# A change to a kernel

A Trainium2 kernel in raw Bass. Each change is traced through the code before it is run; then its result is given, and at the end why.

## The inputs

From the reference program:

~~~python
kernel_name = 'mk_decoder_preln_d1_seqx_r2_5d5f21'
~~~

The reference program's inputs, by name, type and shape:

~~~text
x: float32 [2, 1024, 512]
ctx_1024: float32 [2, 2048, 512]
L0_attn_qkv_w: float32 [1536, 512]
L0_attn_qkv_b: float32 [1536]
L0_attn_out_w: float32 [512, 512]
L0_attn_out_b: float32 [512]
L0_xattn_Wq: float32 [512, 512]
L0_xattn_bq: float32 [512]
L0_xattn_Wk: float32 [512, 512]
L0_xattn_bk: float32 [512]
L0_xattn_Wv: float32 [512, 512]
L0_xattn_bv: float32 [512]
L0_ffn_w_gate: int32 [1536, 512]
L0_ffn_w_up: int32 [1536, 512]
L0_ffn_w_down: int32 [512, 1536]
~~~

## The kernel

This version passes the check below. Parts that the changes do not touch are left out, as marked.

~~~python
from contextlib import ExitStack
import concourse.bass as bass
from concourse import mybir
F32 = mybir.dt.float32
F32R = mybir.dt.float32r
I32 = mybir.dt.int32
ALU = mybir.AluOpType
ACT = mybir.ActivationFunctionType
AX = mybir.AxisListType
P = 128
NB = 2
T = 2048
D = 512
DK = D // P
SEQ = 512
ST = SEQ // P
NT = T // P
HG = 4
HPG = 4
DH = 32
H = HG * HPG
HALO = 8
WIN = P + 2 * HALO
# ... lines 24 to 31 left out
LN_EPS = 1e-5
NORM_EPS = 1e-6
# ... lines 34 to 40 stand in the diff
SRING = 20
FIRST = 12
# ... lines 43 to 46 left out
def value_parts(s, n):
    if s == NS - 1:
        return {7: (0,), 8: (1, 2), 9: (3,)}.get(n, ())
# ... lines 50 to 52 left out
def ring_uses():
# ... lines 54 to 57 left out
    yield from (("kt", 0, 0), ("qt", 0, 0), ("kt", 0, 1), ("qt", 0, 1), ("bq",), ("bk",))
    for s in range(NS):
        more = s + 1 < NS
# ... lines 61 to 102 left out
class Ring:
    def __init__(self, sem, work):
        self.work, self.order = work, list(ring_uses())
        self.nth = {key: n for n, key in enumerate(self.order)}
        self.filled, self.act_freed, self.dve_freed, self.sc_copied, self.m_done = (
            sem(n) for n in ("filled", "act_freed", "dve_freed", "sc_copied", "m_done"))
# ... lines 109 to 111 left out
    def bank(self, key):
        return self.work[:, self.nth[key] % NR, :]
    def wait_filled(self, eng, key):
        eng.wait_ge(self.filled, sum(k[0] not in ("len", "c", "mt") for k in self.order[:self.nth[key] + 1]))
    def wait_freed(self, eng, key):
        n = self.nth[key]
        eng.wait_ge(self.freed_by[n], sum(f is self.freed_by[n] for f in self.freed_by[:n + 1]))
    def wait_last(self, eng, n):
        self.wait_freed(eng, [key for m, key in enumerate(self.order) if m % NR == n][-1])
# ... lines 121 to 129 left out
class Plan:
    def __init__(self, nc, at):
        self.nc, self.at = nc, at
    def put(self, name, shape, dt=F32):
        n = 4
        for d in shape[1:]:
            n *= d
        n += -n % 32
        where, self.at = self.at, self.at + n
        return self.nc.alloc_sbuf_tensor_at(name, shape, dt, offset=where)
    def skip(self, n):
        self.at += n
# ... lines 142 to 145 left out
def decoder_layer(nc, x, ctx_n, ctx_t, wqkv_t, qkv_b, wo_t, out_b, wq_t, bq, wk_t, bk, wv, bv,
# ... lines 147 to 150 left out
    with ExitStack() as ctx:
        def sb(scope, name, shape, dt=F32):
            return scope.enter_context(nc.sbuf_tensor(name, shape, dt))
        def sem(name):
            return ctx.enter_context(nc.semaphore(name))
        score = ctx.enter_context(nc.psum_tensor("score", [P, 4, 512], F32))
        work = ctx.enter_context(nc.psum_tensor("work", [P, 4, 512], F32))
# ... lines 158 to 163 left out
        at = nc.sbuf_base + -nc.sbuf_base % 32
        links = {n: sem(n) for n in ("exp_done", "pv_done", "o_copied", "x1_stored", "qp_stored", "cb_done")}
        ffn = ffn_programs(nc, at, sem, score, work, ident, mhalf, wait_pad,
                           wg_t, wu_t, wd_t, x2_dram, out)
        cross = cross_programs(nc, at, sem, score, work, ident, q_const, small, ring, links,
                               ctx_n, ctx_t, wv, bv, x1_dram, qp_dram, x2_dram, ffn)
        attention_phase(nc, ctx, Plan(nc, at), sem, score, ident, mhalf, wait_pad, q_const, work, ring, links,
                        x, wqkv_t, qkv_b, wo_t, out_b, wq_t, bq, wk_t, bk, x1_dram, qp_dram, cross)
def attention_phase(nc, ctx, plan, sem, score, ident, mhalf, wait_pad, q_const, work, ring, links,
                    x, wqkv_t, qkv_b, wo_t, out_b, wq_t, bq, wk_t, bk, x1_dram, qp_dram, cross):
    sb = plan.put
# ... lines 175 to 179 left out
    xt_h = sb("xt_h", [P, DK, SEQ], F32R)
    xt_l = sb("xt_l", [P, DK, SEQ], F32R)
    x_in = sb("x_in", [P, 3, D])
    qkb_row = sb("qkb_row", [P, 2, PC])
# ... lines 184 to 193 stand in the diff
    rsum = sb("rsum", [P, SEQ])
    o_sc = sb("o_sc", [P, SEQ])
    over_wo = Plan(nc, plan.at)
# ... lines 197 to 207 stand in the diff
    wqb_row = sb("wqb_row", [P, D])
    ob_row = sb("ob_row", [P, D])
    xn = sb("xn", [P, 2, D])
    over_xs = Plan(nc, plan.at)
    xs = sb("xs", [P, ST, D])
# ... lines 213 to 219 stand in the diff
    ss = sb("ss", [P, NH])
    ru = sb("ru", [P, NH])
    rnrm = sb("rnrm", [P, NH])
    stats1 = sb("stats1", [P, ST, 6])
    cols = Plan(nc, plan.at).put("cols", [P, 3, DK])
# ... lines 225 to 236 left out
    q_h = over_ot.put("wq_h", [P, DK, D], F32R)
    q_l = over_ot.put("wq_l", [P, DK, D], F32R)
    wide = over_sums.put("wide", [P, 2, DK, P])
    wide_at = over_x2t.at
    k_h = over_x2t.put("wk_h", [P, DK, D], F32R)
    k_l = over_x2t.put("wk_l", [P, DK, D], F32R)
    over_k = Plan(nc, wide_at)
# ... lines 244 to 251 left out
    ob_landed = sem("ob_landed")
    set_hi = sem("set_hi")
# ... lines 254 to 260 stand in the diff
    qkv_b_v = qkv_b.rearrange("(r n) -> r n", r=2)
    wqkv_v = wqkv_t.rearrange("(k p) (g n) -> p g k n", p=P, g=2)
# ... lines 263 to 265 left out
    parts = pieces_of[0] + [bias_of[0], (raw_q[:], q_h[:], q_l[:], w_landed[0], 16),
                            (raw_k[:], k_h[:], k_l[:], w_landed[1], 16)]
    parts += pieces_of[1] + [bias_of[1], (raw_o[:], wo_h[:], wo_l[:], w_landed[2], 16)]
    KEYS, WQ, WK, SECOND, VALUES, WO = DK, DK + 1, DK + 2, DK + 3, 2 * DK + 3, 2 * DK + 4
    scb, o_bank, r_bank = score[:, 0:2, :], score[:, 2, :], score[:, 3, :]
    nth, bank, wait_filled, wait_freed = ring.nth, ring.bank, ring.wait_filled, ring.wait_freed
    filled, act_freed, dve_freed = ring.filled, ring.act_freed, ring.dve_freed
# ... lines 273 to 282 left out
    def group(s, g):
        return s * HG + g
    def pieces(k):
        half = SEQ // 2
        return (slice(0, half), slice(half, SEQ)) if k == NS * HG - 1 else (slice(0, SEQ),)
# ... lines 288 to 295 left out
    ss_done = sem("ss_done")
    nw_done = sem("newton_done")
# ... lines 298 to 303 stand in the diff
    pv_done = links["pv_done"]
    o_copied = links["o_copied"]
# ... lines 306 to 311 left out
    x1_stored = links["x1_stored"]
    qp_stored = links["qp_stored"]
# ... lines 314 to 319 stand in the diff
        def _(sp):
            def next_tile(k):
                sp.wait_ge(xn_done, nth_norm[(1, (k - 3) // ST, (k - 3) % ST)] + 1)
                sp.wait_ge(xin_landed[k % 3], 16 * (k // 3))
                sp.dma_start(x_in[:, k % 3, :], x_v[k // ST][:, k % ST, :]).then_inc(xin_landed[k % 3], 16)
            def store(s):
                wait_freed(sp, ("o", s, ST - 1))
                sp.dma_start(x1_v[s], xs[:]).then_inc(x1_stored, 16)
# ... lines 328 to 333 stand in the diff
                sp.dma_start(raw[:, 0, k, :], wqkv_v[:, 0, k, :]).then_inc(wqkv_landed[0][k], 16)
            sp.dma_start(qkb_row[:], qkv_b_v[:, 0:PC].partition_broadcast(P)).then_inc(qkb_landed, 16)
            next_tile(3)
# ... lines 337 to 348 left out
            for k in range(4, ST + 3):
# ... lines 350 to 361 stand in the diff
                    wait_freed(sp, ("qk", s, 1, ST - 1))
                    cross.load_q(sp, 0)
# ... lines 364 to 369 stand in the diff
                    sp.wait_ge(xs_landed, 16 * s)
                    sp.dma_start(xs[:], x_v[s]).then_inc(xs_landed, 16)
            cross.load_ct(sp, 5)
            sp.wait_ge(pv_done, NS * UN)
# ... lines 374 to 376 left out
            cross.load_ct(sp, 6)
            store(NS - 1)
            for n in range(7, LEAD // 2 + 2):
                cross.load_ct(sp, n)
# ... lines 381 to 385 left out
        def _(pool):
            PL = nc.gpsimd
            def constants(pool):
                PL.memset(mhalf[:], -0.5).then_inc(consts, 1)
# ... lines 390 to 405 stand in the diff
            def root1(s, t):
                k = s * ST + t
                pool.wait_ge(ve1_done, k + 1)
                PL.tensor_tensor(rstd1[:, t:t + 1], ve1[:, t:t + 1], mhalf[:, 0:1], ALU.pow).then_inc(pw1_done, 1)
                pool.wait_ge(pw1_done, k + 1)
                PL.tensor_scalar(nb1[:, t:t + 1], mv1[:, t, 0:1], rstd1[:, t:t + 1], -1.0, ALU.mult, ALU.mult)\
                    .then_inc(rstd1_done, 1)
            def root2(s, t):
# ... lines 414 to 417 left out
                PL.tensor_tensor(rstd2[:, t:t + 1], ve2[:, t:t + 1], mhalf[:, 0:1], ALU.pow).then_inc(pw2_done, 1)
                pool.wait_ge(pw2_done, k + 1)
                PL.tensor_scalar(nb2[:, t:t + 1], mv2[:, t, 0:1], rstd2[:, t:t + 1], -1.0, ALU.mult, ALU.mult)\
# ... lines 421 to 427 left out
            def mask(s, n):
                lo, w, c0 = window(n % ST)
                pool.wait_ge(exp_done, s * UN + n + 1)
                PL.tensor_tensor(probs[:, n % 2, :, 0:w], probs[:, n % 2, :, 0:w],
                                 band[:, c0:c0 + w].unsqueeze(1).to_broadcast([P, HPG, w]),
                                 ALU.mult).then_inc(p_ready, 1)
            def out_scale(k):
                for n, c in enumerate(pieces(k)):
                    pool.wait_ge(rs_done, 2 * k + 2 if len(pieces(k)) == 1 else 2 * k + n + 1)
                    if n == 0:
                        pool.wait_ge(o_copied, 2 * k + 2)
                    PL.tensor_tensor(o_sc[:, c], o_sc[:, c], rsum[:, c], ALU.mult).then_inc(os_done, 1)
            def out_lo(k):
                for n, c in enumerate(pieces(k)):
                    pool.wait_ge(ot_hi, k + n + 1)
                    PL.tensor_tensor(ot_l[:, k % HG, c], o_sc[:, c], ot_h[:, k % HG, c].bitcast(F32),
                                     ALU.subtract).then_inc(ot_lo, 1)
            def out_bias(s, t):
                pool.wait_ge(xs_landed, 16 * s + 16)
                PL.tensor_tensor(xs[:, t, :], xs[:, t, :], ob_row[:], ALU.add).then_inc(xb_done, 1)
            constants(pool)
            for t in range(ST):
# ... lines 450 to 464 stand in the diff
                        out_bias(s - 1, 2 * n - 3)
# ... lines 466 to 469 left out
                    if n in (2, 3, 4, 5) and more:
# ... lines 471 to 484 stand in the diff
            for t in range(ST):
# ... lines 486 to 490 left out
        def _(act):
            A = nc.scalar
            def part_hi(n):
                src, hi, _, landed, count = parts[n]
                act.wait_ge(landed, count)
                A.copy(hi, src).then_inc(set_hi, 1)
            def product_hi(m):
                act.wait_ge(prod_ready, m + 1)
                A.copy(wp_h[:, m, :], score[:, m, :]).then_inc(prod_hi, 1)
# ... lines 500 to 506 left out
            def norm2(s, t):
                key = (2, s, t)
                act.wait_ge(rstd2_done, s * ST + t + 1)
                free_buffer(key)
                A.activation(xn_of(key), xs[:, t, :], ACT.Identity, bias=nb2[:, t:t + 1],
                             scale=rstd2[:, t:t + 1]).then_inc(xn_done, 1)
# ... lines 513 to 520 left out
            def turned(kind, s, t, dst, done):
                wait_filled(act, (kind, s, t))
                A.copy(dst[:, :, P * t:P * t + P], bank((kind, s, t)).rearrange("p (k c) -> p k c", k=DK))\
                    .then_inc(done, 1)
            def squares(s, p, t):
# ... lines 526 to 528 left out
                A.activation(sq[:].rearrange("p (g n) -> p g n", g=2), qk[:, :, t, :], ACT.Square).then_inc(sq_done, 1)
            def v_tile(s, p, t):
                key = ("v", s, p, t)
                wait_filled(act, key)
# ... lines 533 to 543 stand in the diff
                act.wait_ge(s_ready, u + 1)
                if u >= 2:
                    act.wait_ge(pv_done, u - 1)
                A.activation(probs[:, n % 2].rearrange("p (a h) w -> p a h w", a=2)[:, :, :, 0:w],
                             scb[:, :, 0:2 * WIN].rearrange("p a (h w) -> p a h w", h=2)[:, :, :, 0:w],
                             ACT.Exp).then_inc(exp_done, 1)
            def copy_out(k):
# ... lines 551 to 553 left out
                A.copy(rsum[:], r_bank).then_inc(o_copied, 1)
                A.copy(o_sc[:], o_bank).then_inc(o_copied, 1)
            def out_hi(k):
                for n, c in enumerate(pieces(k)):
                    act.wait_ge(os_done, k + n + 1)
                    A.copy(ot_h[:, k % HG, c], o_sc[:, c]).then_inc(ot_hi, 1)
            def query(s, m):
# ... lines 561 to 564 left out
                A.activation(xs[:, m, :], bank(key), ACT.Identity, bias=bqp[:, m:m + 1]).then_inc(act_freed, 1)
# ... lines 566 to 590 left out
            v_tile(0, 0, 3)
            product_hi(1)
# ... lines 593 to 617 stand in the diff
                            v_tile(s, 1, m)
# ... lines 619 to 631 stand in the diff
                    else:
                        if more:
# ... lines 634 to 640 stand in the diff
                            cross.act_ct(act, (n - FIRST + 2) // 2)
                        for j in context_parts(s, n):
# ... lines 643 to 647 left out
                    if n in (7, 8, 9) and s:
                        norm2(s - 1, n - 7)
                    if s == NS - 1 and FIRST - 2 <= n < FIRST:
                        wait_filled(act, ("v", s, 1, ST - 1))
                        cross.act_query(act, 0, n - FIRST + 2)
# ... lines 653 to 665 stand in the diff
            cross.act_ct(act, 3)
            cross.act_scores(act, 4)
            out_hi(group(s, 3))
# ... lines 669 to 671 left out
            norm2(s, 0)
            norm2(s, 1)
# ... lines 674 to 677 left out
            norm2(s, 2)
            turned("y", s, 1, x2t_h, y_hi)
            cross.act_scores(act, 9)
            norm2(s, 3)
# ... lines 682 to 708 left out
        def _(dve):
# ... lines 710 to 733 left out
            def turned(kind, s, t, hi, lo, hi_done):
                dve.wait_ge(hi_done, s * ST + t + 1)
                V.tensor_tensor(lo[:, :, P * t:P * t + P], bank((kind, s, t)).rearrange("p (k c) -> p k c", k=DK),
                                hi[:, :, P * t:P * t + P].bitcast(F32), ALU.subtract).then_inc(dve_freed, 1)
            def product_lo(m):
                dve.wait_ge(prod_hi, m + 1)
                V.tensor_tensor(wp_l[:, m, :], score[:, m, :], wp_h[:, m, :].bitcast(F32),
                                ALU.subtract).then_inc(prod_lo, 1)
            def part_lo(n):
                src, hi, lo, _, _ = parts[n]
                dve.wait_ge(set_hi, n + 1)
                V.tensor_tensor(lo, src, hi.bitcast(F32), ALU.subtract).then_inc(set_lo, 1)
            def qk_tile(s, p, t):
                key = ("qk", s, p, t)
                wait_filled(dve, key)
                V.tensor_tensor(qk[:, :, t, :], bank(key).rearrange("p (g n) -> p g n", g=2),
                                qkb_row[:, p, :].rearrange("p (g n) -> p g n", g=2), ALU.add).then_inc(dve_freed, 1)
# ... lines 751 to 755 left out
            def lengths(s, p):
# ... lines 757 to 764 left out
                V.tensor_scalar(ry.bitcast(I32), ry.bitcast(I32), -1.0, float(0x5F3759DF),
                                ALU.mult, ALU.add).then_inc(nw_done, 1)
                c = 2
                for _ in range(3):
                    dve.wait_ge(nw_done, k * NCHAIN + c)
                    V.scalar_tensor_tensor(ru[:], ry, -0.5, ss[:], ALU.mult, ALU.mult).then_inc(nw_done, 1)
                    dve.wait_ge(nw_done, k * NCHAIN + c + 1)
                    V.tensor_tensor(ru[:], ru[:], ry, ALU.mult).then_inc(nw_done, 1)
                    dve.wait_ge(nw_done, k * NCHAIN + c + 2)
                    V.scalar_tensor_tensor(ry, ru[:], 1.5, ry, ALU.add, ALU.mult).then_inc(nw_done, 1)
# ... lines 775 to 777 left out
                V.tensor_tensor(ry, ss[:], ry, ALU.mult).then_inc(len_done, 1)
# ... lines 779 to 781 left out
                if k:
                    dve.wait_ge(qk_done, 2 * k)
# ... lines 784 to 798 stand in the diff
                V.reciprocal(rsum[:, c], rsum[:, c]).then_inc(rs_done, 1)
            def residual(s, t):
# ... lines 801 to 803 left out
                V.tensor_tensor(xs[:, t, :], bank(key), xs[:, t, :], ALU.add).then_inc(dve_freed, 1)
                wait_freed(dve, key)
            def constant(s, t):
                wait_filled(dve, ("y", s, t))
                tile = xn_of((2, s, t))
                V.scalar_tensor_tensor(tile, tile, 1.0, wqb_row[:], ALU.mult, ALU.mult,
# ... lines 810 to 841 left out
            V.tensor_copy(wqb_row[:], bank(("wqb",))).then_inc(dve_freed, 1)
# ... lines 843 to 847 left out
            dve.wait_ge(consts, CONSTS)
# ... lines 849 to 851 left out
            for s in range(NS):
                more = s + 1 < NS
                for n in range(UN):
                    t = n % ST
                    if n == 0:
                        heads_lo(s, 1)
                        if not s:
                            wait_filled(dve, ("bq",))
                            V.tensor_copy(bqp[:], bank(("bq",))[:, 0:DK]).then_inc(dve_freed, 1)
                            wait_filled(dve, ("bk",))
                            V.tensor_copy(bqbk[:], bank(("bk",))[:, 0:1]).then_inc(dve_freed, 1)
                    if n == 6:
                        if not s:
                            wait_filled(dve, ("ob",))
                            dve.wait_ge(ob_landed, 16)
                            V.tensor_tensor(ob_row[:], bank(("ob",)), ob_row[:], ALU.add).then_inc(dve_freed, 1)
# ... lines 868 to 880 left out
                    elif n < 8:
# ... lines 882 to 885 left out
                    elif n < 12 and more:
# ... lines 887 to 900 stand in the diff
                        if more:
# ... lines 902 to 967 left out
        def _(pe):
            PE = nc.tensor
# ... lines 970 to 995 left out
            def heads(s, g):
                pe.wait_ge(qk_done, group(s, g) + 1)
                for kind, off in (("kt", P), ("qt", 0)):
                    out = take((kind, s, g))
                    for t in range(ST):
                        last = PE.transpose(out[:, P * t:P * t + P], qk[:, g % 2, t, off:off + P], ident[:])
                    last.then_inc(filled, 1)
# ... lines 1003 to 1007 left out
            def bias_columns():
                out = take(("bq",))
                pe.wait_ge(wide_ready, 1)
                for m in range(DK):
                    for e in range(DK):
                        last = PE.matmul(out[:, m:m + 1], raw_k[:, e, P * m:P * m + P], cols[:, 0, e:e + 1],
# ... lines 1014 to 1016 left out
                for e in range(DK):
                    last = PE.matmul(out[:, 0:1], wide[:, 0, e, :], cols[:, 0, e:e + 1],
                                     start=e == 0, stop=e == DK - 1)
                last.then_inc(filled, 1)
            def bias_row(key, n, w_h, w_l):
                out = take(key)
                for e in range(DK):
                    last = three(PE, out, wide_h[n][:, e, :], wide_l[n][:, e, :], w_h[:, e, :], w_l[:, e, :],
                                 e == 0, e == DK - 1)
                last.then_inc(filled, 1)
            def scores(s, n):
# ... lines 1028 to 1045 stand in the diff
                lo, w, c0 = window(i)
                k = group(s, g)
                wait_freed(pe, ("v", s, g // 2, i))
                pe.wait_ge(p_ready, s * UN + n + 1)
                if i == 0 and k:
                    pe.wait_ge(o_copied, 2 * k)
                for h in range(HPG):
                    r = slice(DH * h, DH * h + DH)
                    PE.matmul(o_bank[r, lo:lo + w], v[:, g, i, DH * h:DH * h + DH],
                              probs[:, n % 2, h, 0:w], start=i == 0, stop=i == ST - 1, skip_group_check=True)
                for h in range(HPG):
                    r = slice(DH * h, DH * h + DH)
                    last = PE.matmul(r_bank[r, lo:lo + w], ones[:], probs[:, n % 2, h, 0:w],
                                     start=i == 0, stop=i == ST - 1, skip_group_check=True)
                last.then_inc(pv_done, 1)
# ... lines 1061 to 1075 left out
            pe.wait_ge(consts, CONSTS)
# ... lines 1077 to 1086 left out
            bias_row(("wqb",), 0, q_h, q_l)
# ... lines 1088 to 1090 left out
            pe.wait_ge(set_lo, WK + 1)
            product(0)
# ... lines 1093 to 1111 stand in the diff
                            bias_row(("ob",), 1, wo_h, wo_l)
                        heads(s, 2)
                    if n == 14 and more:
                        heads(s + 1, 0)
# ... lines 1116 to 1121 left out
                    elif n < 8:
# ... lines 1123 to 1128 left out
                    elif n < 12:
# ... lines 1130 to 1135 left out
                    else:
                        if more:
                            project_v(s + 1, 0, t)
                        for m in query_parts(s, n):
                            project_query(s - 1, m)
# ... lines 1141 to 1153 stand in the diff
            project_out(s, 1)
            cross.pe_scores(pe, 7)
# ... lines 1156 to 1179 left out
        self.load_q, self.load_ct, self.load_cn, self.sync, self.pool = (
            programs[n] for n in ("load_q", "load_ct", "load_cn", "sync", "pool"))
# ... lines 1182 to 1188 left out
def cross_programs(nc, at, sem, score, work, ident, q_const, small, ring, links,
                   ctx_n, ctx_t, wv, bv, x1_dram, qp_dram, x2_dram, ffn):
    def put(name, offset, shape, dt=F32):
        return Plan(nc, at + offset).put(name, shape, dt)
    q_h = [put("x_q0_h", 0, [P, DK, SEQ], F32R), put("x_q1_h", 127488, [P, DK, SEQ], F32R)]
    q_l = [put("x_q0_l", 8192, [P, DK, SEQ], F32R), put("x_q1_l", 135680, [P, DK, SEQ], F32R)]
# ... lines 1195 to 1289 left out
    def load_ct(sp, n):
        if n >= 2:
            sp.wait_ge(ct_lo, n - 1)
        sp.dma_start(ct_raw[:, n % 2].rearrange("p k c -> p (k c)"), ctx_t[n // NP // (NS // NB), n % NP])\
            .then_inc(ct_landed[n % 2], 16)
# ... lines 1295 to 1369 left out
    A = nc.scalar
    def act_query(act, g, h):
# ... lines 1372 to 1375 left out
        A.copy(q_h[g % 2][:, c, :], q_raw[min(g, 1)][:, c, :]).then_inc(q_hi, 1)
    def act_ct(act, n):
# ... lines 1378 to 1380 left out
        A.copy(ct_h[:, n % 2], ct_raw[:, n % 2]).then_inc(ct_hi, 1)
    def act_cn(act, m):
# ... lines 1383 to 1385 left out
        A.copy(cn_h[:, m % 2], cn_raw[:, m % 2]).then_inc(cn_hi, 1)
    def act_wv(act, h):
        act.wait_ge(wv_landed, 16)
        A.copy(wv_h[:, 2 * h:2 * h + 2, :], wv_raw[:, 2 * h:2 * h + 2, :]).then_inc(wv_hi, 1)
    def act_scores(act, j):
        act.wait_ge(sc_ready, j + 1)
        A.copy(s_at(j), s_bank(j)).then_inc(sc_copied, 1)
    def act_probs(act, j):
# ... lines 1394 to 1397 left out
        A.activation(pr[:, j % 2, :], s_at(j), ACT.Exp).then_inc(e_done, 1)
# ... lines 1399 to 1401 left out
        A.copy(pt_h[:, j % 2, :], pr[:, j % 2, :]).then_inc(pth_done, 1)
    def act_out(act, g, d):
# ... lines 1404 to 1411 left out
        A.copy(ot_h[:, d, :], score[:, d, :]).then_inc(oth_done, 1)
# ... lines 1413 to 1445 left out
    V = nc.vector
    def dve_query(dve, g, h):
        dve.wait_ge(q_hi, 2 * g + h + 1)
        c = slice(2 * h, 2 * h + 2)
        V.tensor_tensor(q_l[g % 2][:, c, :], q_raw[min(g, 1)][:, c, :], q_h[g % 2][:, c, :].bitcast(F32),
                        ALU.subtract).then_inc(q_lo, 1)
    def dve_ct(dve, n):
        dve.wait_ge(ct_hi, n + 1)
        V.tensor_tensor(ct_l[:, n % 2], ct_raw[:, n % 2], ct_h[:, n % 2].bitcast(F32), ALU.subtract).then_inc(ct_lo, 1)
    def dve_cn(dve, m):
        dve.wait_ge(cn_hi, m + 1)
        V.tensor_tensor(cn_l[:, m % 2], cn_raw[:, m % 2], cn_h[:, m % 2].bitcast(F32), ALU.subtract).then_inc(cn_lo, 1)
    def dve_wv(dve, h):
        c = slice(2 * h, 2 * h + 2)
        dve.wait_ge(wv_hi, h + 1)
        V.tensor_tensor(wv_l[:, c, :], wv_raw[:, c, :], wv_h[:, c, :].bitcast(F32), ALU.subtract).then_inc(wv_lo, 1)
# ... lines 1462 to 1472 left out
    def dve_shift(dve, g):
        dve.wait_ge(mt_ready, g + 1)
        bank = ring.bank(("mt",)) if not g else work[:, shift_bank(g), :]
        V.reduce_max(mxr[:], bank.rearrange("p (t c) -> p t c", t=ST), AX.X).then_inc(m_done, 1)
        dve.wait_ge(m_done, g + 1)
        qc = q_const[:, ST * g:ST * g + ST]
        V.scalar_tensor_tensor(negm[:], mxr[:], -1.0, qc, ALU.mult, ALU.subtract).then_inc(negm_done, 1)
# ... lines 1480 to 1502 left out
    def dve_out(dve, g, d):
        dve.wait_ge(oth_done, DK * g + d + 1)
        V.tensor_tensor(ot_l[:, d, :], score[:, d, :], ot_h[:, d, :].bitcast(F32), ALU.subtract).then_inc(otl_done, 1)
# ... lines 1506 to 1564 left out
    PE = nc.tensor
# ... lines 1566 to 1613 left out
    def pe_weighted(pe, j):
# ... lines 1615 to 1618 left out
        for d in range(DK):
            if not j:
                if d == 0:
                    pe.wait_ge(exp_done, NS * UN)
                if d == 2:
                    pe.wait_ge(o_copied, 2 * NS * HG)
# ... lines 1625 to 1736 left out
def ffn_programs(nc, at, sem, score, work, ident, mhalf, wait_pad, wg_t, wu_t, wd_t, x2_dram, out):
    def put(name, offset, shape, dt=F32):
        return Plan(nc, at + offset).put(name, shape, dt)
# ... lines 1740 to 1805 left out
    W_AT = (0, 2, 1, 3, 4, 5, 6)
    W_PIECE = (1, 2, 1, 2, 2, 2, 3)
    def bank(key):
        if key[0] == "p" and key[3] == 2:
            key = key[:3] + (0,)
        return banks[bank_of[key]]
# ... lines 1812 to 1886 left out
    PL = nc.gpsimd
# ... lines 1888 to 1892 left out
    def pool_tokens(pool, s, n):
        half1, half2 = xn[:, 0:ST], xn[:, ST:TH]
        if n == 0:
# ... lines 1896 to 1898 left out
            PL.tensor_tensor(tn[:, 0], half2[:, :, 0:HK], half1[:, :, 0:HK], ALU.subtract).then_inc(tn_done, 1)
        elif n == 1:
            pool.wait_ge(tn_done, 4 * s + 1)
            PL.tensor_tensor(tn[:, 1], half2[:, :, HK:D], tn[:, 0], ALU.subtract).then_inc(tn_done, 1)
        elif n == 2:
            PL.tensor_tensor(half2[:, :, 0:HK], half2[:, :, HK:D], half2[:, :, 0:HK], ALU.subtract).then_inc(tn_done, 1)
        else:
            pool.wait_ge(tn_done, 4 * s + 2)
            PL.tensor_tensor(tn[:, 2], tn[:, 1], half1[:, :, HK:D], ALU.subtract).then_inc(tn_done, 1)
    def pool_weights(pool, n, i):
# ... lines 1909 to 1913 left out
        if i == 0:
# ... lines 1915 to 1917 left out
            PL.tensor_tensor(place(2), blk(1, 0), blk(1, 1), ALU.add).then_inc(wsum_done, 1)
        elif i == 1:
            PL.tensor_tensor(place(1), blk(0, 0), blk(1, 0), ALU.subtract).then_inc(wsum_done, 1)
        elif i == 2:
            pool.wait_ge(wsum_done, 4 * n + 1)
            PL.tensor_tensor(place(0), place(2), blk(0, 0), ALU.subtract).then_inc(wsum_done, 1)
        else:
            pool.wait_ge(wsum_done, 4 * n + 3)
            PL.tensor_tensor(place(3), blk(0, 1), place(0), ALU.subtract).then_inc(wsum_done, 1)
    def pool_hidden(pool, it, q):
        pool.wait_ge(hidh_done, 4 * it + hidden_order(it).index(q) + 1)
        PL.tensor_tensor(hid[:, q, 1, :], g[:, q, :], hid[:, q, 0, :].bitcast(F32), ALU.subtract).then_inc(hidl_done, 1)
# ... lines 1930 to 1944 left out
    A = nc.scalar
    def act_float(act, n):
        it, m = n // 2, n % 2
        act.wait_ge(w_staged[m], 16 * it + 16)
        A.copy(stage[:, m], stage[:, m].bitcast(I32)).then_inc(w_float, 1)
    def act_weights(act, n, piece):
        m = n % 2
        if piece == 0:
# ... lines 1953 to 1957 left out
            A.copy(w_parts(n, 0)[0], raw_parts(m)[0]).then_inc(w_hi, 1)
        elif piece == 1:
            act.wait_ge(wsum_done, 4 * n + 4)
            A.copy(w_parts(n, 0)[1], wsum[:]).then_inc(w_hi, 1)
        else:
            A.copy(w_parts(n, 0)[2], raw_parts(m)[1]).then_inc(w_hi, 1)
    def act_turned(act, s, j):
        for k in range(2):
            wait_pe(act, "x", s, j, k)
            A.copy(xt[j][0][:, k, :], bank(("x", s, j, k))).then_inc(xt_hi, 1)
    def act_first(act, it, m):
# ... lines 1969 to 1971 left out
        A.copy(m1[:], bank(("p", it, m, 0))).then_inc(m1_done, 1)
    def act_silu(act, it, q):
# ... lines 1974 to 1980 left out
        A.activation(g[:, q, :], src, ACT.Silu, scale=WSCALE).then_inc(silu_done, 1)
    def act_hidden(act, it, q):
# ... lines 1983 to 1985 left out
        A.copy(hid[:, q, 0, :], g[:, q, :]).then_inc(hidh_done, 1)
    def act_down(act, it):
# ... lines 1988 to 1992 left out
        A.copy(wd_part(it, 0), wd_raw[:]).then_inc(wd_hi, 1)
# ... lines 1994 to 2037 left out
    V = nc.vector
# ... lines 2039 to 2056 left out
    def dve_weights(dve, n, piece):
        hi, lo = w_parts(n, 0)[piece], w_parts(n, 1)[piece]
        dve.wait_ge(w_hi, 3 * n + piece + 1)
        src = wsum[:] if piece == 1 else raw_parts(n % 2)[piece // 2]
        V.tensor_tensor(lo, src, hi.bitcast(F32), ALU.subtract).then_inc(w_lo, 1)
# ... lines 2062 to 2066 left out
    def dve_u2(dve, it, m):
        wait_pe(dve, "p", it, m, 1)
        dve.wait_ge(m1_done, 2 * it + m + 1)
        V.tensor_tensor(U2, bank(("p", it, m, 1)), m1[:], ALU.add).then_inc(sums_done, 1)
    def dve_u3(dve, it, m):
# ... lines 2072 to 2075 left out
        V.tensor_tensor(U3, bank(("p", it, m, 3)), U2, ALU.add).then_inc(sums_done, 1)
    def dve_u4(dve, it, m):
        wait_pe(dve, "p", it, m, 4)
        V.tensor_tensor(U4, bank(("p", it, m, 4)), U2, ALU.add).then_inc(sums_done, 1)
        dve.wait_ge(sums_done, sums_count(it, m, 2))
        V.tensor_tensor(C22, bank(("p", it, m, 4)), U3, ALU.add).then_inc(sums_done, 1)
# ... lines 2082 to 2188 left out
    PE = nc.tensor
# ... lines 2190 to 2209 left out
    def product(pe, it, m, j):
# ... lines 2211 to 2218 left out
        at = W_AT[j]
# ... lines 2220 to 2227 left out
    def down(pe, it, n):
# ... lines 2229 to 2233 left out
        tiles = (0, 3) if t < ST else (2, 1)
# ... lines 2235 to 2347 left out
~~~

## The check

Each version is built for the chip and then run in the instruction-level simulator with its race detector on. The run must end, and the outputs must be finite and agree with the reference within bounds. A version can fail by a data race, a semaphore race, a deadlock, NaN or inf, wrong values, a read of memory that it has not written, or a refusal by the build. The simulator fills memory that was never written with NaN and refuses most reads of bytes that still belong to an earlier tile.

## Change 1, to the kernel above

~~~diff
--- before.py
+++ after.py
@@ -34,7 +34,7 @@
 WSCALE = 1.0 / 127.0
 NS = 2 * NB
 UN = HG * ST
-LATE = (7, 15)
+MOVED = 3 * 4 * 16
 NCHAIN = 11
 NR = 4
 LEAD = 20
@@ -184,10 +184,8 @@
     qk = sb("qk", [P, 2, ST, 2 * P])
     v = sb("v", [P, HG, ST, P])
     over = Plan(nc, plan.at)
-    qbd_h = sb("qbd_h", [P, 2, 2, SEQ], F32R)
-    qbd_l = sb("qbd_l", [P, 2, 2, SEQ], F32R)
-    kt_h = sb("kt_h", [P, 2, SEQ], F32R)
-    kt_l = sb("kt_l", [P, 2, SEQ], F32R)
+    stack = sb("stack", [P, HPG, 2, SEQ], F32R)
+    heads_even = sb("heads_even", [P, 4, SEQ], F32R)
     probs = sb("probs", [P, 2, HPG, WIN])
     sq = sb("sq", [P, PC])
     over_sums = Plan(nc, plan.at)
@@ -197,11 +195,13 @@
     wo_h = sb("wo_h", [P, DK, D], F32R)
     wo_l = sb("wo_l", [P, DK, D], F32R)
     over_ot = Plan(nc, plan.at)
+    heads_ot = Plan(nc, plan.at).put("heads_ot", [P, 2 * HG, SEQ], F32R)
     ot_h = sb("ot_h", [P, HG, SEQ], F32R)
     ot_l = sb("ot_l", [P, HG, SEQ], F32R)
     wp_h = sb("wp_h", [P, DK, D], F32R)
     wp_l = sb("wp_l", [P, DK, D], F32R)
     over_x2t = Plan(nc, plan.at)
+    heads_x2t = Plan(nc, plan.at).put("heads_x2t", [P, 2 * DK, SEQ], F32R)
     x2t_h = sb("x2t_h", [P, DK, SEQ], F32R)
     x2t_l = sb("x2t_l", [P, DK, SEQ], F32R)
     over_rows = Plan(nc, plan.at)
@@ -213,7 +213,6 @@
     bqp = sb("bqp", [P, DK])
     bqbk = sb("bqbk", [P, 1])
     ones = sb("ones", [P, DH])
-    hmask = sb("hmask", [P, 2])
     band = sb("band", [P, WIN])
     NH = 2 * ST * 2 * HPG
     NU = 2 * 2 * HPG
@@ -254,7 +253,7 @@
     set_lo = sem("set_lo")
     wide_ready = sem("wide_ready")
     consts = sem("consts")
-    CONSTS = 8 + HPG
+    CONSTS = 7
     prod_ready = sem("prod_ready")
     prod_hi = sem("prod_hi")
     prod_lo = sem("prod_lo")
@@ -298,6 +297,7 @@
     len_done = sem("len_done")
     qk_done = sem("qk_done")
     kq_hi = sem("kq_hi")
+    stacked = [sem(f"stacked{b}") for b in range(2)]
     s_ready = sem("s_ready")
     exp_done = links["exp_done"]
     p_ready = sem("p_ready")
@@ -314,6 +314,8 @@
     def window(i):
         lo, hi = max(0, P * i - HALO), min(SEQ, P * i + P + HALO)
         return lo, hi - lo, lo - (P * i - HALO)
+    def turned_heads(g):
+        return {1: (heads_x2t, (2, 3, 4, 5)), 3: (heads_ot, (2, 3, 6, 7))}.get(g, (heads_even, (0, 1, 2, 3)))
     x1_v = x1_dram.rearrange("(s t p) d -> s p t d", t=ST, p=P)
     with nc.Block() as block:
         @block.sync
@@ -328,6 +330,19 @@
             def store_q(s):
                 wait_freed(sp, ("z", s, DK - 1))
                 sp.dma_start(qp_dram[s], xs[:]).then_inc(qp_stored, 16)
+            def stack_heads(s, g, b):
+                k = group(s, g)
+                if b == 0:
+                    wait_freed(sp, ("qt", s, g))
+                if k:
+                    sp.wait_ge(s_ready, ST * (k - 1) + 3 + b)
+                c = slice(SEQ // 2 + HALO, SEQ) if b else slice(0, SEQ // 2 + HALO)
+                parts_of, (k_h, k_l, q_h, q_l) = turned_heads(g)
+                for h in range(HPG):
+                    r = slice(DH * h, DH * h + DH)
+                    for i, (of_k, of_q) in enumerate(((k_h, q_h), (k_l, q_h), (k_h, q_l))):
+                        sp.dma_start(stack[DH * i:DH * i + DH, h, :, c].bitcast(F32),
+                                     parts_of[r, of_k:of_q + 1:of_q - of_k, c].bitcast(F32)).then_inc(stacked[b], 16)
             for t in range(3):
                 sp.dma_start(x_in[:, t, :], x_v[0][:, t, :]).then_inc(xin_landed[t], 16)
             for k in range(DK):
@@ -350,12 +365,21 @@
                 next_tile(k)
             wait_filled(sp, ("wqb",))
             sp.dma_start(ob_row[:], out_b.partition_broadcast(P)).then_inc(ob_landed, 16)
+            for b in range(2):
+                stack_heads(0, 0, b)
             for s in range(NS):
-                for k in range(ST * (s + 1) + 3, min(ST * (s + 2) + 3, ST * NS)):
+                for b in range(2):
+                    stack_heads(s, 1, b)
+                tiles = range(ST * (s + 1) + 3, min(ST * (s + 2) + 3, ST * NS))
+                for k in tiles[:3]:
                     next_tile(k)
                 if not s:
                     sp.wait_ge(set_lo, WO + 1)
                     sp.dma_start(xs[:], x_v[0]).then_inc(xs_landed, 16)
+                stack_heads(s, 2, 0)
+                for k in tiles[3:]:
+                    next_tile(k)
+                stack_heads(s, 2, 1)
                 if s:
                     store(s - 1)
                 if s == NS - 1:
@@ -364,6 +388,11 @@
                     wait_filled(sp, ("qt", s, 3))
                     for n in range(5):
                         cross.load_ct(sp, n)
+                for b in range(2):
+                    stack_heads(s, 3, b)
+                if s + 1 < NS:
+                    for b in range(2):
+                        stack_heads(s + 1, 0, b)
                 if s:
                     store_q(s - 1)
                     sp.wait_ge(qp_stored, 16 * s)
@@ -390,16 +419,12 @@
                 PL.memset(ident[:], 0.0).then_inc(consts, 1)
                 PL.memset(band[:], 1.0).then_inc(consts, 1)
                 PL.memset(ones[:], 1.0).then_inc(consts, 1)
-                PL.memset(hmask[:], 0.0).then_inc(consts, 1)
-                pool.wait_ge(consts, 5)
-                for h in range(HPG):
-                    PL.memset(hmask[DH * h:DH * h + DH, h % 2:h % 2 + 1], 1.0).then_inc(consts, 1)
-                pool.wait_ge(consts, 5 + HPG)
+                pool.wait_ge(consts, 4)
                 PL.affine_select(out=ident[:], in_=ident[:], compare_op=ALU.not_equal, fill=1.0,
                                  base=0, pattern=[[-1, P]], channel_multiplier=1).then_inc(consts, 1)
                 PL.affine_select(out=band[:], in_=band[:], compare_op=ALU.is_ge, fill=0.0,
                                  base=0, pattern=[[1, WIN]], channel_multiplier=-1).then_inc(consts, 1)
-                pool.wait_ge(consts, 7 + HPG)
+                pool.wait_ge(consts, 6)
                 PL.affine_select(out=band[:], in_=band[:], compare_op=ALU.is_ge, fill=0.0,
                                  base=2 * HALO, pattern=[[-1, WIN]], channel_multiplier=1).then_inc(consts, 1)
                 pool.wait_ge(consts, CONSTS)
@@ -450,15 +475,13 @@
                 root1(0, t)
             scale_units(0, 0)
             scale_units(0, 1)
-            mask(0, 0)
             for s in range(NS):
                 more = s + 1 < NS
                 for n in range(UN):
-                    if n not in LATE:
-                        mask(s, n + 1)
-                    if n == 1 and s:
+                    mask(s, n)
+                    if n == 2 and s:
                         out_scale(group(s, -1))
-                    if n == 2 and s:
+                    if n == 3 and s:
                         out_lo(group(s, -1))
                     if n in (2, 3) and s:
                         out_bias(s - 1, 2 * n - 4)
@@ -471,14 +494,10 @@
                         root1(s + 1, n - 2)
                     if n in (6, 7, 8, 9) and s:
                         root2(s - 1, n - 6)
-                    if n in (6, 9, 13):
-                        out_scale(group(s, n // 4 - 1))
-                    if n == 7:
-                        mask(s, 8)
                     if n in (7, 10, 14):
-                        out_lo(group(s, {7: 0, 10: 1, 14: 2}[n]))
-                    if n == 15 and more:
-                        mask(s + 1, 0)
+                        out_scale(group(s, {7: 0, 10: 1, 14: 2}[n]))
+                    if n in (8, 11, 15):
+                        out_lo(group(s, {8: 0, 11: 1, 15: 2}[n]))
             s = NS - 1
             out_scale(group(s, 3))
             out_lo(group(s, 3))
@@ -533,11 +552,15 @@
                 A.copy(v[:, 2 * p:2 * p + 2, t, :], bank(key)[:, 0:PV].rearrange("p (g n) -> p g n", g=2))\
                     .then_inc(act_freed, 1)
             def heads_hi(s, g):
+                parts_of, (k_h, _, q_h, _) = turned_heads(g)
+                k = group(s, g)
+                if k >= 2:
+                    for b in range(2):
+                        act.wait_ge(stacked[b], MOVED * (k - 1))
                 wait_filled(act, ("kt", s, g))
-                A.copy(kt_h[:, g % 2, :], bank(("kt", s, g))).then_inc(kq_hi, 1)
+                A.copy(parts_of[:, k_h, :], bank(("kt", s, g))).then_inc(kq_hi, 1)
                 wait_filled(act, ("qt", s, g))
-                for j in range(2):
-                    A.mul(qbd_h[:, g % 2, j, :], bank(("qt", s, g)), hmask[:, j:j + 1]).then_inc(kq_hi, 1)
+                A.copy(parts_of[:, q_h, :], bank(("qt", s, g))).then_inc(kq_hi, 1)
             def exp(s, n):
                 lo, w, c0 = window(n % ST)
                 u = s * UN + n
@@ -593,25 +616,23 @@
             act.wait_ge(consts, CONSTS)
             act.wait_ge(set_lo, VALUES)
             heads_hi(0, 0)
-            heads_hi(0, 1)
             product_hi(2)
             product_hi(3)
-            exp(0, 0)
+            heads_hi(0, 1)
             for s in range(NS):
                 more = s + 1 < NS
                 for n in range(UN):
                     t = n % ST
-                    if t == 0 and (s or n):
+                    if t == 1 and (s or n > 1):
                         copy_out(group(s, n // 4 - 1))
-                    if n not in LATE:
-                        exp(s, n + 1)
+                    exp(s, n)
                     if n == 6:
                         heads_hi(s, 2)
                     if n == 14 and more:
                         heads_hi(s + 1, 0)
                     if n < 4:
                         squares(s, 1, t)
-                        if n == 2 and s:
+                        if n == 3 and s:
                             out_hi(group(s, -1))
                     elif n < 8:
                         for m in value_parts(s, n):
@@ -619,13 +640,15 @@
                         if more:
                             turned("x", s + 1, t, xt_h, x_hi)
                     elif n < 12:
+                        if n == 8:
+                            out_hi(group(s, 0))
                         for m in value_parts(s, n):
                             v_tile(s, 1, m)
                         if more:
                             squares(s + 1, 0, t)
-                        if n == 10:
-                            if s:
-                                norm2(s - 1, 3)
+                        if n == 10 and s:
+                            norm2(s - 1, 3)
+                        if n == 11:
                             out_hi(group(s, 1))
                         if s:
                             turned("y", s - 1, t, x2t_h, y_hi)
@@ -634,7 +657,7 @@
                             v_tile(s + 1, 0, t)
                         for m in query_parts(s, n):
                             query(s - 1, m)
-                        if n == 14:
+                        if n == 15:
                             out_hi(group(s, 2))
                     if s == NS - 1:
                         if n in (FIRST, FIRST + 2):
@@ -653,13 +676,8 @@
                     if s == NS - 1 and n == FIRST - 1:
                         cross.act_ct(act, 0)
                     if n == 7:
-                        exp(s, 8)
                         heads_hi(s, 3)
-                        if s:
-                            wait_filled(act, ("o", s - 1, ST - 1))
-                        out_hi(group(s, 0))
                     if n == 15 and more:
-                        exp(s + 1, 0)
                         heads_hi(s + 1, 1)
             s = NS - 1
             copy_out(group(s, 3))
@@ -784,15 +802,14 @@
                 V.reciprocal(rnrm[:].rearrange("p (g t h) -> p t g h", g=2, t=ST),
                              ry.rearrange("p (t g h) -> p t g h", g=2, t=ST)).then_inc(dve_freed, 1)
             def heads_lo(s, g):
+                parts_of, (k_h, k_l, q_h, q_l) = turned_heads(g)
                 k = group(s, g)
-                dve.wait_ge(kq_hi, k * 3 + 1)
-                V.tensor_tensor(kt_l[:, g % 2, :], bank(("kt", s, g)), kt_h[:, g % 2, :].bitcast(F32),
+                dve.wait_ge(kq_hi, k * 2 + 1)
+                V.tensor_tensor(parts_of[:, k_l, :], bank(("kt", s, g)), parts_of[:, k_h, :].bitcast(F32),
                                 ALU.subtract).then_inc(dve_freed, 1)
-                dve.wait_ge(kq_hi, k * 3 + 3)
-                for j in range(2):
-                    last = V.scalar_tensor_tensor(qbd_l[:, g % 2, j, :], bank(("qt", s, g)), hmask[:, j:j + 1],
-                                                  qbd_h[:, g % 2, j, :].bitcast(F32), ALU.mult, ALU.subtract)
-                last.then_inc(dve_freed, 1)
+                dve.wait_ge(kq_hi, k * 2 + 2)
+                V.tensor_tensor(parts_of[:, q_l, :], bank(("qt", s, g)), parts_of[:, q_h, :].bitcast(F32),
+                                ALU.subtract).then_inc(dve_freed, 1)
             def inverse(k, half):
                 c = slice(half * SEQ // 2, (half + 1) * SEQ // 2)
                 dve.wait_ge(o_copied, 2 * k + 1)
@@ -887,14 +904,14 @@
                         qk_tile(s + 1, 0, t)
                     if n in (1, 2, 3, 5) and more:
                         spread1(s + 1, {1: 0, 2: 1, 3: 2, 5: 3}[n])
-                    if n in (0, 1) and s:
-                        inverse(group(s, -1), n)
-                    if n in (5, 6):
-                        inverse(group(s, 0), n - 5)
-                    if n in (8, 9):
-                        inverse(group(s, 1), n - 8)
-                    if n in (12, 13):
-                        inverse(group(s, 2), n - 12)
+                    if n in (1, 2) and s:
+                        inverse(group(s, -1), n - 1)
+                    if n in (6, 7):
+                        inverse(group(s, 0), n - 6)
+                    if n in (9, 10):
+                        inverse(group(s, 1), n - 9)
+                    if n in (13, 14):
+                        inverse(group(s, 2), n - 13)
                     if n < 4:
                         square_sums(s, 1, t)
                     if 8 <= n < 12:
@@ -1028,18 +1045,14 @@
                 g, i = n // ST, n % ST
                 lo, w, c0 = window(i)
                 u = s * UN + n
-                if i == 0:
-                    wait_freed(pe, ("qt", s, g))
+                if i % 2 == 0:
+                    pe.wait_ge(stacked[i // 2], MOVED * (group(s, g) + 1))
                 if u:
                     pe.wait_ge(exp_done, u)
-                out = [scb[:, a, 0:2 * WIN].rearrange("p (h w) -> p h w", h=2)[:, :, 0:w] for a in range(2)]
-                c = slice(P * i, P * i + P)
-                for kt, qt, first_mm, last_mm in ((kt_h, qbd_h, True, False), (kt_h, qbd_l, False, False),
-                                                  (kt_l, qbd_h, False, True)):
-                    for a in range(2):
-                        r = slice(64 * a, 64 * a + 64)
-                        last = PE.matmul(out[a], kt[r, g % 2, c], qt[r, g % 2, :, lo:lo + w],
-                                         start=first_mm, stop=last_mm)
+                for h in range(HPG):
+                    out = scb[:, h // 2, WIN * (h % 2):WIN * (h % 2) + w]
+                    last = PE.matmul(out, stack[0:3 * DH, h, 0, P * i:P * i + P], stack[0:3 * DH, h, 1, lo:lo + w],
+                                     start=True, stop=True)
                 last.then_inc(s_ready, 1)
             def weighted(s, n):
                 g, i = n // ST, n % ST
@@ -1093,19 +1106,16 @@
             project_v(0, 0, 3)
             product(1)
             heads(0, 0)
-            heads(0, 1)
             product(2)
             product(3)
-            pe.wait_ge(prod_lo, 2)
-            scores(0, 0)
+            heads(0, 1)
             bias_columns()
             pe.wait_ge(prod_lo, DK)
             for s in range(NS):
                 more = s + 1 < NS
                 for n in range(UN):
                     t = n % ST
-                    if n not in LATE:
-                        scores(s, n + 1)
+                    scores(s, n)
                     if n == 6:
                         if not s:
                             pe.wait_ge(set_lo, WO + 1)
@@ -1141,13 +1151,15 @@
                         for j in context_parts(s, n):
                             cross.pe_scores(pe, j)
                     if n == 7:
-                        scores(s, 8)
                         heads(s, 3)
                     if n == 15 and more:
-                        scores(s + 1, 0)
                         heads(s + 1, 1)
-                    weighted(s, n)
+                    if n:
+                        weighted(s, n - 1)
+                    elif s:
+                        weighted(s - 1, UN - 1)
             s = NS - 1
+            weighted(s, UN - 1)
             for j in (4, 5, 6):
                 cross.pe_scores(pe, j)
             project_out(s, 0)
~~~

### Trace

**1. Hunks in order.**
- Constants: `LATE` goes, `MOVED = 192` comes.
- Buffers: `qbd_h/l` and `kt_h/l` become `stack` and `heads_even`. `heads_ot` is laid over `ot_h/ot_l`, `heads_x2t` over `x2t_h/x2t_l`. `hmask` goes.
- `CONSTS` goes from 12 to 7. Semaphores `stacked[0..1]` and helper `turned_heads` are added.
- SP: `stack_heads` is added and called around `next_tile`, `store` and `load_ct`.
- Pool: hmask memsets go; `mask`, `out_scale` and `out_lo` shift.
- ACT: `heads_hi` writes two slots and waits on `stacked`; `exp(s, n)` replaces `exp(s, n + 1)`; `copy_out` and `out_hi` shift; one `wait_filled` on "o" goes.
- DVE: `heads_lo` works on slots; `inverse` shifts by one.
- PE: `scores` issues one 96-row matmul per head; `weighted` lags by one unit; `heads(0, 1)` follows `product(3)`.

**2. Space.** Old: 8192 + 8192 + 4096 + 4096 = 24576 bytes. New: `stack` 4·2·512·4 = 16384, `heads_even` 8192, again 24576. `heads_ot` and `heads_x2t` are 16384 each, equal to the pairs they cover. Later offsets move only by `hmask`.

**3. Constants count.** Four memsets, then ident and band selects (6), then the last band select (7). `CONSTS = 7` agrees.

**4. Slices and products.** Slots (0,1,2,3) give 0:3:2 = {0,2}, 1:3:1 = {1,2}, 0:4:3 = {0,3}. Slots (2,3,6,7) give {2,6}, {3,6}, {2,7}. Partitions 0-31 hold k_h,q_h; 32-63 k_l,q_h; 64-95 k_h,q_l. Their sum over 96 rows is the old three-term product. Head h lands at bank h//2, column 144·(h%2), where `exp` reads it. Both DMA sides are bitcast to F32, so this HWDGE copy does not cast, as the Trainium skill's DMA page on casts requires. Whether the builder wants a rounding producer for an F32R operand, the Trainium skill does not say.

**5. Do two `start=True` matmuls in one score bank hurt each other?** h=1 clears the bank's written bits, but h=0 is already a finished single matmul. The PSUM page says bits are cleared, not data, and nothing accumulates later. No damage.

**6. Does the half split cover the windows?** b=0 copies columns 0..263. i=1 needs k 128..255 and q 120..263, both inside. i=2 waits for b=1 and also reads k 256..263 from b=0. The next group's b=0 copy waits `s_ready >= 4(k-1)+3`, that is, i=2 done; b=1 waits for i=3. Covered.

**7. Can group k's increments meet group k-1's wait on `stacked`?** Twelve DMAs of 16 share each semaphore. For k=1, b=0 waits `s_ready >= 3`, and PE reached that only after `stacked[0] >= 192`, the full total. b=1 waits 4, after `stacked[1] >= 192`. Every wait is at a full total, and the next group's copies are issued only after PE has passed its wait for that total, so there is no semaphore race.

**8. Slots over x2t.** `heads_hi(0, 1)` overwrites parts of `wk_h/wk_l`. It waits for filled kt(0,1), and PE issues that after `product(3)`; matmuls complete in program order. Later, kt(s+1,1) follows the queries of n=12..15. The `turned("y")` at n=8 follows `exp(s, 8)`, hence the group 1 stack wait. What `over_k` holds is left out.

**9. Slots over ot, with the "o" wait removed.** `heads_hi(s, 3)` at n=7 waits for filled kt(s,3), which PE issues at the end of n=7. The n<8 PE body holding `project_out` is left out, but the old wait for ("o", s-1, 3) at this place put it by n=7. `out_hi(group(s, 0))` comes later on ACT. `out_hi(group(s, 2))` at n=15 follows `exp(s, 15)`, whose scores waited for both copies of group 3.

**10. Does SP reach each stack copy before PE needs it? Early trips.** At s=0, stack(0,0) precedes the loop and `scores(0,0)` waits 192. stack(0,1,0) waits `s_ready >= 3`, given by scores 2. Before stack(0,2,0) SP passes tiles 7, 8 and 9, which need the xn of sequence 1, tiles 0..2. Those ACT lines are left out, though `root1` for them sits at n=2..4, before `scores(0,8)`. Middle s: `store(s-1)` precedes stack(s,3), needed by `scores(s,12)`; its "o" tiles are consumed before that.

**11. Last trip, s=3.** SP order is stack(3,2,1), `store(2)`, `load_q`, `wait_filled(("qt", 3, 3))`, then
`for n in range(5): cross.load_ct(sp, n)`, and only then
`for b in range(2): stack_heads(s, 3, b)`.
`load_ct` begins `if n >= 2: sp.wait_ge(ct_lo, n - 1)`.
- n=0 and 1: no wait.
- n=2: `ct_lo >= 1`, from `dve_ct(0)`, which needs `act_ct(0)`. ACT calls it at `n == FIRST - 1` = 11. Reachable: scores 8..11 use group 2, already stacked.
- n=3: `ct_lo >= 2`, from `dve_ct(1)`, which waits `ct_hi >= 2`, that is `act_ct(1)`.

**12. Where is `act_ct(1)`?** Under `if n in (FIRST, FIRST + 2):` it is `cross.act_ct(act, (n - FIRST + 2) // 2)`, giving 1 at n=12 and 2 at n=14. ACT's iteration first runs `exp(s, n)`, here `exp(3, 12)`, u=60, waiting `s_ready >= 61`. That is the increment of `scores(3, 12)`. There g=3, i=0, so PE first does `pe.wait_ge(stacked[0], MOVED * (group(s, g) + 1))` = 192·16 = 3072.

**13. Does anything else supply it?** Before stack(3,3,0), fifteen groups have given 15·192 = 2880. The remaining 192 come only from that call, which sits behind `load_ct(3)` and `load_ct(4)` in SP's program order. The printed increments of `ct_hi` and `ct_lo` are only those in `act_ct` and `dve_ct`; an `act_ct(1)` earlier than n=12 would clash with the printed indices 0, 1, 2, 3. The cycle is: SP at `ct_lo >= 2`, DVE at `ct_hi >= 2`, ACT at `s_ready >= 61`, PE at `stacked[0] >= 3072`, back to SP. The old code had no stack DMA behind these loads, so PE could go on and `act_ct(1)` ran. `load_ct(4)`, needing `act_ct(2)` at n=14, would close the same cycle again.

**14. Other places.** Pool and DVE shifts match: `copy_out` at n=5, `inverse` at 6 and 7, `out_scale` at 7, `out_lo` at 8 after `out_hi` at 8. `weighted(s, n-1)` needs the mask of n-1 and the freed `("v", s, g // 2, i)` of that unit. At i=0 it waits `o_copied >= 2k`; for k=1 it runs at PE n=5, and ACT's `copy_out` at n=5 needs `pv_done` of unit 3, issued at PE n=4. No cycle there.

**15. Weighing.** Data movement, ranges and reuse guards hold on the printed lines. The unseen F32R producer rule is a small refusal risk. The circular wait in the last sequence does not depend on timing, so the forecast is a hang at group 3 of s=3.

Verdict before the run: it deadlocks (chance of passing: 4 in 100).

### Result

The version deadlocked.

~~~text
DeadlockException: Deadlock detected!
simulate(): machine quiescent with 10 timeline(s) still parked — deadlock:
  Core 0: ACT waits for PE, PE waits for SP, SP waits for DVE, DVE waits for ACT.
  Core 0: ACT is stuck at I-2522 (EventSemaphore, just before kernel.py:570): s_ready (Sem234) is 60 and must be >= 61. PE I-9505 (Matmult, kernel.py:1054) would add 1, but comes 4 instructions after I-9501, where PE is stuck; 3 more instructions would add to it.
  Core 0: PE is stuck at I-9501 (EventSemaphore, just before kernel.py:1054): stacked0 (Sem232) is 2880 and must be >= 3072. SP I-670 (DMACopy, kernel.py:344) would add 16, but comes 3 instructions after I-665, where SP is stuck; 11 more instructions would add to it.
  Core 0: SP is stuck at I-665 (DMACopy, kernel.py:1305): ct_lo_done (Sem148) is 1 and must be >= 2. DVE I-4956 (TensorTensor, kernel.py:1466) would add 1, but DVE is stuck at it; 30 more instructions would add to it.
  Core 0: DVE is stuck at I-4956 (TensorTensor, kernel.py:1466): ct_hi_done (Sem147) is 1 and must be >= 2. ACT I-2528 (TensorCopy, kernel.py:1393) would add 1, but comes 4 instructions after I-2522, where ACT is stuck; 30 more instructions would add to it.
~~~

## Trying a fix

Steps 11 to 13 found this cycle: SP stops in `load_ct(3)` with `ct_lo_done` 1 below 2, so `stacked0` stays at 2880 below 3072 and `s_ready` at 60 below 61. A repair by SP's order alone must place group 3's `stacked[0]` copies ahead of `load_ct(2)` to `load_ct(4)`, which wait, and its `stacked[1]` copies ahead of `load_ct(4)`.

~~~diff
--- before.py
+++ after.py
@@ -387,8 +387,11 @@
                     cross.load_q(sp, 0)
                     wait_filled(sp, ("qt", s, 3))
-                    for n in range(5):
+                    for n in range(2):
                         cross.load_ct(sp, n)
                 for b in range(2):
                     stack_heads(s, 3, b)
+                if s == NS - 1:
+                    for n in range(2, 5):
+                        cross.load_ct(sp, n)
                 if s + 1 < NS:
                     for b in range(2):
~~~

Group 3's copies then wait only for the filled and freed heads and for `s_ready` 59 and 60, which `scores(3, 10)` and `scores(3, 11)` give. `stacked[0]` reaches 3072, `exp(3, 12)` runs, and `act_ct(1)` follows. Loads 0 to 4 keep their order, and no count or space changes. The remaining risk is a fault the hang hid, likely a cross buffer in left-out lines over `stack` or the head slots. That risk is moderate. Chance of passing: 77 in 100.

The patched version passed the check.

The pass confirms the cycle and the patch cures it, with the stacked copies and matmuls of the change kept. The cause's "must place" is too strong for `load_ct(2)`: its `ct_lo >= 1` comes from `act_ct(0)` at n=11, which needs no group 3 copy. `act_ct(0)` follows `exp(3, 11)`, which waits for the same `s_ready` 60 as the later of group 3's copies, so the patch may send `load_ct(2)` on either side of them. The patched version was not run on a chip.

## Why change 1 failed

Each engine's block takes its waits in program order, so a copy queued behind a wait cannot help to satisfy it; the messages show this, with SP's I-670 behind I-665, where SP is stuck. Before the change, scores waited for `("qt", s, g)` to be freed, not for an SP DMA behind those loads. A chip would hang as well: the Trainium skill's page on debugging hangs lists unsatisfiable semaphore waits as a cause. Not run on a chip.

The trace in hindsight. Steps 11 to 13 decided it, and they hold. The pass of the patched version settles the F32R doubt of step 4 for build and simulator, since `stack_heads` and its bitcasts are unchanged there. Steps 8, 9 and 10 leaned on left-out lines: what `over_k` holds, the PE body for n<8, and the ACT `xn` lines. The patched version keeps those placements and passed with the race detector on. The second closing of the cycle, through `load_ct(4)` and `act_ct(2)`, follows from the code but was masked by the first stop; the patch removes it too.

To carry over. When operand movement is handed to a DMA queue, list every wait ahead of the new copies in the issuing engine's program and follow each to its producer, especially in last-trip branches. None may need a result of the compute that the copies feed.
